# A change to a kernel

A Trainium2 kernel in Tile for eight cores. Each change is traced through the code before it is run; then its result is given, and at the end why.

## The inputs

From the reference program:

~~~python
kernel_name = 'mk_seq_postln_d1_jaxref_r4_9d5e8f'
~~~

The reference program's inputs, by name, type and shape, before any split over the cores:

~~~text
L0_attn_hidden_states: bfloat16 [1, 2048, 512]
L0_attn_Wq: bfloat16 [512, 2048]
L0_attn_bq: bfloat16 [2048]
L0_attn_Wcmp: bfloat16 [512, 1]
L0_attn_bcmp: bfloat16 [1]
L0_attn_Wk: bfloat16 [512, 128]
L0_attn_bk: bfloat16 [128]
L0_attn_Wv: bfloat16 [512, 128]
L0_attn_bv: bfloat16 [128]
L0_attn_Wlk: bfloat16 [512, 2048]
L0_attn_blk: bfloat16 [2048]
L0_attn_Wlv: bfloat16 [512, 2048]
L0_attn_blv: bfloat16 [2048]
L0_attn_qn_w: bfloat16 [128]
L0_attn_kn_w: bfloat16 [128]
L0_attn_Wo: bfloat16 [2048, 512]
L0_attn_bo: bfloat16 [512]
L0_ffn_gate_w: bfloat16 [16, 512]
L0_ffn_expert_bias: bfloat16 [16]
L0_ffn_w1: bfloat16 [16, 512, 352]
L0_ffn_w2: bfloat16 [16, 352, 512]
L0_ffn_w3: bfloat16 [16, 512, 352]
L0_ffn_sw1: bfloat16 [512, 704]
L0_ffn_sw2: bfloat16 [704, 512]
L0_ffn_sw3: bfloat16 [512, 704]
~~~

## The kernel

This version passes the check below.

~~~python
from concourse import mybir
import concourse.bass as bass
import numpy as np
import ml_dtypes
A = mybir.AluOpType
ACT = mybir.ActivationFunctionType
X = mybir.AxisListType.X
BF = mybir.dt.bfloat16
F = mybir.dt.float32
ALL = ("core_a", "core_b", "hbm")
RG = [list(range(8))]
NEG = -1e30
NT = 16
NA = 14
def input_shard_spec():
    col = (None, ALL)
    return {
        "L0_attn_Wq": col,
        "L0_attn_Wlk": col,
        "L0_attn_Wlv": col,
        "L0_attn_bq": (ALL,),
        "L0_attn_blk": (ALL,),
        "L0_attn_blv": (ALL,),
    }
def _tables():
    half = 32
    inv = 1.0 / 10000.0 ** (np.arange(half, dtype=np.float32) * np.float32(2.0 / 64))
    inv = inv.astype(np.float32)
    def cs(pos):
        ang = pos.astype(np.float32)[..., None] * inv
        c, s = np.cos(ang), np.sin(ang)
        cc = np.concatenate([c, c], -1)
        ss = np.concatenate([-s, s], -1)
        return cc, ss
    p = np.arange(128)[:, None]
    cc, ss = cs(np.arange(NT)[None, :] * 128 + p)
    ce, se = cs((np.arange(4)[None, :] * 128 + p + 1) * 4 - 1)
    return cc, ss, ce, se
def kernel(tc, ins, outs):
    nc = tc.nc
    out = outs[0][:]
    bf = ml_dtypes.bfloat16
    g = {k[3:]: v[:] for k, v in ins.items()}
    x = g["attn_hidden_states"][0]
    def inline(a, name):
        return nc.inline_tensor(np.ascontiguousarray(a), name=name)
    ccn, ssn, cen, sen = _tables()
    q_ = np.arange(128)[:, None]
    k_ = np.arange(128)[None, :]
    mprev = np.where(k_ >= q_, 0.0, NEG)
    mcur = np.where(k_ <= q_, 0.0, NEG)
    cmask = np.where(np.arange(32)[None, :] * 4 + 3 <= q_, 0.0, NEG)
    bmask = (q_ // 4 == np.arange(32)[None, :]).astype(np.float32)
    e0 = np.zeros((128, 128)); e0[0] = 1.0
    ident = np.eye(128)
    cb = np.concatenate([ident, 0.5 * ident, e0, mprev, mcur, cmask, bmask], 1).astype(bf)
    cb_d = inline(cb, "cb")
    tabd = inline(np.stack([ccn, ssn], 2).astype(np.float32), "tab")
    tabed = inline(np.stack([cen, sen], 2).astype(np.float32), "tabe")
    idf_d = inline(np.eye(128, dtype=np.float32), "idf")
    pid = nc.sync.partition_id()
    tt, ts = nc.vector.tensor_tensor, nc.vector.tensor_scalar
    def collective(o, i, **kw):
        with tc.collective(replica_groups=RG, shared_outs=[o], sems=1) as cc:
            (r,) = cc.sems
            n = cc.remote_dma_broadcast_einops(o, i, remote_sem=r, **kw)
            cc.wait_inc(r, n, acquire=[o])
    with (
        tc.sbuf_pool(name="keep", bufs=1) as K,
        tc.sbuf_pool(name="kwk", bufs=2) as KW,
        tc.tile_pool(name="dr", bufs=1, space=bass.MemoryType.DRAM) as DR,
        tc.psum_pool(name="ps", bufs=1) as PS,
    ):
        def pR(shape, dt=F):
            return PS.tile(shape, dt, tag="R", bufs=3, name="pR")
        def pS(shape, dt=F):
            return PS.tile(shape, dt, tag="S", bufs=2, name="pS")
        def pQ(shape, dt=F):
            return PS.tile(shape, dt, tag="Q", bufs=2, name="pQ")
        def pL(shape, dt=F):
            return PS.tile(shape, dt, tag="L", bufs=1, name="pL")
        cbt = K.tile([128, cb.shape[1]], BF, name="cbt")
        ide, idh, e0t = cbt[:, 0:128], cbt[:, 128:256], cbt[:, 256:384]
        mloc, cmk, bmk = cbt[:, 384:640], cbt[:, 640:672], cbt[:, 672:704]
        idf = K.tile([128, 128], F, name="idf")
        mhalf = K.tile([128, 8], F, name="mhalf")
        wo = K.tile([128, 16, 512], BF, name="wo")
        w1a = K.tile([128, 4, 2816], BF, name="w1a")
        w3a = K.tile([128, 4, 2816], BF, name="w3a")
        w2a = K.tile([128, NA, 512], BF, name="w2a")
        s1 = K.tile([128, 4, 704], BF, name="s1")
        s3 = K.tile([128, 4, 704], BF, name="s3")
        s2 = K.tile([128, 6, 512], BF, name="s2")
        rctx = [K.tile([128, 8, 256], BF, name=f"rctx{r}") for r in range(2)]
        xres = K.tile([128, 2, 512], BF, name="xres")
        bot = K.tile([128, 512], BF, name="bot")
        gw = K.tile([16, 512], BF, name="gw")
        gwT = K.tile([128, 4, 16], F, name="gwT")
        eb = K.tile([128, 16], BF, name="eb")
        x1, x1T, cwb = [], [], []
        def post_tiles(P, r):
            x1.append(P.tile([128, 512], F, name=f"x1_{r}"))
            x1T.append(P.tile([128, 4, 128], BF, name=f"x1T{r}"))
            cwb.append(P.tile([128, 16, 128], BF, name=f"cwb{r}"))
        post_tiles(K, 0)
        cwd = [DR.tile([16, 128], BF, name=f"cwd{r}") for r in range(2)]
        w2v = g["ffn_w2"].rearrange("e h d -> (e h) d").rearrange("(k p) d -> p k d", p=128)
        def layernorm(o, s):
            st6 = KW.tile([128, 6], F, tag="st6", name="st6")
            mv = KW.tile([128, 2], F, tag="mv", name="mv")
            rs = KW.tile([128, 1], F, tag="rs", name="rs")
            nc.vector.bn_stats(out=st6[:], in_=s)
            nc.vector.bn_aggr(out=mv[:], in_=st6[:])
            ts(out=rs[:], in0=mv[:, 1:2], scalar1=1e-5, scalar2=None, op0=A.add)
            nc.gpsimd.tensor_tensor(out=rs[:], in0=rs[:], in1=mhalf[:, 0:1], op=A.pow)
            ts(out=o, in0=s, scalar1=mv[:, 0:1], scalar2=rs[:], op0=A.subtract, op1=A.mult)
        def post(r):
            p = pR([128, 512]) if r else pQ([128, 512])
            for R_ in range(8):
                for h in range(2):
                    nc.tensor.matmul(p[:], lhsT=rctx[r][:, R_, 128 * h:128 * h + 128], rhs=wo[:, 2 * R_ + h], start=(R_ == 0 and h == 0), stop=False)
                if R_ % 2:
                    yield
            nc.tensor.matmul(p[:], lhsT=e0t, rhs=bot[:], start=False, stop=True)
            sres = KW.tile([128, 512], F, tag="sres", bufs=1, name="sres")
            tt(out=sres[:], in0=p[:], in1=xres[:, r], op=A.add)
            layernorm(x1[r][:], sres[:])
            yield
            pt = pR([128, 4, 128])
            for k in range(4):
                nc.tensor.transpose(pt[:, k], x1[r][:, 128 * k:128 * k + 128], idf[:])
            x1Tf = KW.tile([128, 4, 128], F, tag="x1Tf", bufs=1, name="x1Tf")
            nc.scalar.copy(out=x1T[r][:], in_=pt[:])
            nc.vector.tensor_copy(out=x1Tf[:], in_=pt[:])
            yield
            pg = pR([128, 16])
            for k in range(4):
                nc.tensor.matmul(pg[:], lhsT=x1Tf[:, k], rhs=gwT[:, k], start=(k == 0), stop=(k == 3))
            sc = KW.tile([128, 16], F, tag="sc", name="sc")
            ts(out=sc[:], in0=pg[:], scalar1=-80.0, scalar2=-1.0, op0=A.max, op1=A.mult)
            nc.scalar.activation(out=sc[:], in_=sc[:], func=ACT.Exp)
            ts(out=sc[:], in0=sc[:], scalar1=1.0, scalar2=None, op0=A.add)
            nc.vector.reciprocal(out=sc[:], in_=sc[:])
            sb = KW.tile([128, 16], F, tag="sb", name="sb")
            tt(out=sb[:], in0=sc[:], in1=eb[:], op=A.add)
            gp = KW.tile([128, 8], F, tag="gp", name="gp")
            nc.vector.memset(gp[:], NEG)
            nc.vector.reduce_max(out=gp[:, 0:4], in_=sb[:].rearrange("p (a b) -> p a b", b=4), axis=X)
            t8 = KW.tile([128, 8], F, tag="t8", name="t8")
            nc.vector.max(out=t8[:], in_=gp[:])
            gm = KW.tile([128, 4], F, tag="gm", name="gm")
            ts(out=gm[:], in0=gp[:, 0:4], scalar1=t8[:, 1:2], scalar2=None, op0=A.is_ge)
            ts(out=gm[:], in0=gm[:], scalar1=1e30, scalar2=NEG, op0=A.mult, op1=A.add)
            sb4 = sb[:].rearrange("p (a b) -> p a b", b=4)
            tt(out=sb4, in0=sb4, in1=gm[:].unsqueeze(2).to_broadcast([128, 4, 4]), op=A.add)
            t82 = KW.tile([128, 8], F, tag="t82", name="t82")
            nc.vector.max(out=t82[:], in_=sb[:])
            den = KW.tile([128, 1], F, tag="den", name="den")
            cw = KW.tile([128, 16], F, tag="cw", name="cw")
            nc.vector.scalar_tensor_tensor(out=cw[:], in0=sb[:], scalar=t82[:, 3:4], in1=sc[:], op0=A.is_ge, op1=A.mult, accum_out=den[:])
            nc.vector.reciprocal(out=den[:], in_=den[:])
            ts(out=cw[:], in0=cw[:], scalar1=den[:], scalar2=None, op0=A.mult)
            yield
            pcw = pR([16, 128])
            nc.tensor.transpose(pcw[:], cw[:], idf[:])
            cwT = KW.tile([16, 128], BF, tag="cwT", name="cwT")
            nc.vector.tensor_copy(out=cwT[:], in_=pcw[:])
            nc.sync.dma_start(out=cwd[r][:], in_=cwT[:])
            nc.sync.dma_start(out=cwb[r][:], in_=cwd[r][:].partition_broadcast(128))
        with (
            tc.sbuf_pool(name="att", bufs=1) as T,
            tc.sbuf_pool(name="wk", bufs=2) as W,
        ):
            wqkv = T.tile([128, 4, 768], BF, name="wqkv")
            wkv = T.tile([128, 4, 256], BF, name="wkv")
            wc = T.tile([128, 4, 1], BF, name="wc")
            brow = T.tile([128, 768 + 256], BF, name="brow")
            wn = T.tile([128, 2, 128], BF, name="wn")
            wn2 = T.tile([128, 2, 2, 64], F, name="wn2")
            ckT = T.tile([128, 512], BF, name="ckT")
            cv = T.tile([128, 4, 128], BF, name="cv")
            ctxT = [T.tile([128, 8, 256], BF, name=f"ctxT{r}") for r in range(2)]
            psp_bufs = [T.tile([128, 2, 512], BF, name=f"psp{i}") for i in range(2)]
            xv = x.rearrange("(t p) d -> p t d", p=128)
            xn, tabs, ft = [None] * 4, [None] * 4, [None] * NT
            def load_chunk(c):
                s4 = slice(4 * c, 4 * c + 4)
                xn[c] = W.tile([128, 4, 512], BF, tag="xn", bufs=2, name="xn")
                nc.sync.dma_start(out=xn[c][:], in_=xv[:, s4])
            def load_tab(c):
                tabs[c] = W.tile([128, 4, 2, 64], F, tag="tab", bufs=2, name="tab")
                nc.sync.dma_start(out=tabs[c][:], in_=tabd[:][:, 4 * c:4 * c + 4])
            nc.vector.memset(mhalf[:], -0.5)
            nc.gpsimd.memset(brow[:], 0.0)
            nc.scalar.dma_start(out=cbt[:], in_=cb_d[:])
            load_chunk(0)
            nc.scalar.dma_start(out=wc[:], in_=g["attn_Wcmp"].rearrange("(k p) o -> p k o", p=128))
            nc.scalar.dma_start(out=idf[:], in_=idf_d[:])
            for i, (n, w) in enumerate((("bq", "Wq"), ("blk", "Wlk"), ("blv", "Wlv"))):
                nc.sync.dma_start(out=wqkv[:, :, 256 * i:256 * i + 256], in_=g["attn_" + w].rearrange("(k p) d -> p k d", p=128))
            nc.scalar.dma_start(out=wn[:, 0], in_=g["attn_qn_w"].partition_broadcast(128))
            nc.scalar.dma_start(out=wn[:, 1], in_=g["attn_kn_w"].partition_broadcast(128))
            for i, n in enumerate(("bq", "blk", "blv")):
                nc.scalar.dma_start(out=brow[0:1, 256 * i:256 * i + 256], in_=g["attn_" + n].unsqueeze(0))
            load_tab(0)
            for i, n in enumerate(("k", "v")):
                nc.sync.dma_start(out=wkv[:, :, 128 * i:128 * i + 128], in_=g["attn_W" + n].rearrange("(k p) d -> p k d", p=128))
            for i, n in enumerate(("k", "v")):
                nc.sync.dma_start(out=brow[0:1, 768 + 128 * i:768 + 128 * i + 128], in_=g["attn_b" + n].unsqueeze(0))
            tabe = T.tile([128, 4, 2, 64], F, name="tabe")
            nc.sync.dma_start(out=tabe[:], in_=tabed[:])
            load_chunk(1)
            load_tab(1)
            nc.gpsimd.memset(bot[:], 0.0)
            for i in range(2):
                nc.gpsimd.tensor_copy(out=wn2[:, i, 0], in_=wn[:, i, 0:64])
                nc.gpsimd.tensor_copy(out=wn2[:, i, 1, 0:32], in_=wn[:, i, 32:64])
                nc.gpsimd.tensor_copy(out=wn2[:, i, 1, 32:64], in_=wn[:, i, 0:32])
            def fold(t):
                c, tl = t // 4, t % 4
                ft[t] = W.tile([128, 2, 2, 64], F, tag="ft", bufs=3, name="ft")
                nc.gpsimd.tensor_tensor(out=ft[t][:], in0=tabs[c][:, tl].unsqueeze(1).to_broadcast([128, 2, 2, 64]), in1=wn2[:], op=A.mult)
            xT = [None] * 4
            def load_late(i):
                if i == 0:
                    nc.sync.dma_start(out=bot[0:1, :], in_=g["attn_bo"].unsqueeze(0))
                    nc.sync.dma_start(out=eb[:], in_=g["ffn_expert_bias"].partition_broadcast(128))
                    nc.sync.dma_start(out=gw[:], in_=g["ffn_gate_w"])
                    nc.sync.dma_start(out=wo[:], in_=g["attn_Wo"].rearrange("(k p) d -> p k d", p=128))
                    nc.sync.dma_start(out=xres[:, 0], in_=x[bass.ds(pid * 128, 128), :])
                    nc.sync.dma_start(out=xres[:, 1], in_=x[bass.ds(pid * 128 + 1024, 128), :])
                elif i == 1:
                    nc.sync.dma_start(out=s1[:], in_=g["ffn_sw1"].rearrange("(k p) h -> p k h", p=128))
                    nc.sync.dma_start(out=s3[:], in_=g["ffn_sw3"].rearrange("(k p) h -> p k h", p=128))
                    nc.sync.dma_start(out=s2[:, 0:5], in_=g["ffn_sw2"][0:640].rearrange("(k p) d -> p k d", p=128))
                    nc.sync.dma_start(out=s2[0:64, 5], in_=g["ffn_sw2"][640:704])
                    for e in range(8):
                        for d, s in ((w1a, "ffn_w1"), (w3a, "ffn_w3")):
                            nc.sync.dma_start(out=d[:, :, 352 * e:352 * e + 352], in_=g[s][e].rearrange("(k p) h -> p k h", p=128))
                    nc.sync.dma_start(out=w2a[:], in_=w2v[:, 0:NA])
            def chunk(c):
                xT[c] = W.tile([128, 4, 512], BF, tag="xT", bufs=2, name="xT")
                for t2 in range(2):
                    p = pR([128, 4, 256], BF)
                    for i in range(2):
                        for k in range(4):
                            nc.tensor.transpose(p[:, k, 128 * i:128 * i + 128], xn[c][:, 2 * t2 + i, 128 * k:128 * k + 128], ide)
                    if t2 == 0 or c == 0:
                        nc.vector.tensor_copy(out=xT[c][:, :, 256 * t2:256 * t2 + 256], in_=p[:])
                    else:
                        nc.scalar.copy(out=xT[c][:, :, 256:512], in_=p[:])
                    if t2 == 0:
                        yield
            def compress(c):
                pl = pR([128, 4])
                for t in range(4):
                    for k in range(4):
                        nc.tensor.matmul(pl[:, t:t + 1], lhsT=xT[c][:, k, 128 * t:128 * t + 128], rhs=wc[:, k, :], start=(k == 0), stop=(k == 3))
                L = W.tile([128, 4], F, tag="L", name="L")
                nc.vector.tensor_copy(out=L[:], in_=pl[:])
                yield
                yield
                plt = pR([4, 128])
                nc.tensor.transpose(plt[:], L[:], idf[:])
                LT = W.tile([4, 32, 4], F, tag="LT", name="LT")
                mg = W.tile([4, 32], F, tag="mg", name="mg")
                v = plt[:].rearrange("p (a b) -> p a b", b=4)
                nc.vector.reduce_max(out=mg[:], in_=v, axis=X)
                tt(out=LT[:], in0=v, in1=mg[:].unsqueeze(2).to_broadcast([4, 32, 4]), op=A.subtract)
                nc.scalar.activation(out=LT[:], in_=LT[:], func=ACT.Exp)
                yield
                nc.vector.reduce_sum(out=mg[:], in_=LT[:], axis=X)
                nc.vector.reciprocal(out=mg[:], in_=mg[:])
                tt(out=LT[:], in0=LT[:], in1=mg[:].unsqueeze(2).to_broadcast([4, 32, 4]), op=A.mult)
                yield
                pw = pR([128, 4])
                nc.tensor.transpose(pw[:], LT[:].rearrange("p a b -> p (a b)"), idf[0:4, 0:4])
                wt = W.tile([128, 4], F, tag="wt", name="wt")
                nc.vector.tensor_copy(out=wt[:], in_=pw[:])
                Ws = W.tile([128, 4, 32], BF, tag="Ws", name="Ws")
                tt(out=Ws[:], in0=bmk.unsqueeze(1).to_broadcast([128, 4, 32]), in1=wt[:].unsqueeze(2).to_broadcast([128, 4, 32]), op=A.mult)
                yield
                yield
                pe = pR([128, 4, 128])
                for k in range(4):
                    for t in range(4):
                        nc.tensor.matmul(pe[:, k, 32 * t:32 * t + 32], lhsT=xn[c][:, t, 128 * k:128 * k + 128], rhs=Ws[:, t, :], start=True, stop=True)
                ET = W.tile([128, 4, 128], BF, tag="ET", name="ET")
                nc.scalar.copy(out=ET[:], in_=pe[:])
                yield
                yield
                p = pR([128, 256])
                for k in range(4):
                    nc.tensor.matmul(p[:], lhsT=ET[:, k], rhs=wkv[:, k, :], start=(k == 0), stop=False)
                nc.tensor.matmul(p[:], lhsT=e0t, rhs=brow[:, 768:1024], start=False, stop=True)
                sE = W.tile([128, 1], F, tag="sE", name="sE")
                j = W.tile([128, 128], BF, tag="junk", name="junk")
                nc.scalar.activation(out=j[:], in_=p[:, 0:128], func=ACT.Square, accum_out=sE[:])
                AE = W.tile([128, 64], F, tag="AE", name="AE")
                BE = W.tile([128, 64], F, tag="BE", name="BE")
                AEb = W.tile([128, 128], BF, tag="AEb", name="AEb")
                if c == 0:
                    tt(out=tabe[:], in0=tabe[:], in1=wn2[:, 1].unsqueeze(1).to_broadcast([128, 4, 2, 64]), op=A.mult)
                tt(out=AE[:], in0=p[:, 0:64], in1=tabe[:, c, 0], op=A.mult)
                tt(out=BE[:, 0:32], in0=p[:, 32:64], in1=tabe[:, c, 1, 0:32], op=A.mult)
                tt(out=BE[:, 32:64], in0=p[:, 0:32], in1=tabe[:, c, 1, 32:64], op=A.mult)
                tt(out=AEb[:, 0:64], in0=AE[:], in1=BE[:], op=A.add)
                tt(out=AEb[:, 64:128], in0=p[:, 64:128], in1=wn[:, 1, 64:128], op=A.mult)
                nc.scalar.copy(out=cv[:, c], in_=p[:, 128:256])
                nc.gpsimd.tensor_scalar(out=sE[:], in0=sE[:], scalar1=1.0 / 128, scalar2=1e-6, op0=A.mult, op1=A.add)
                nc.gpsimd.tensor_tensor(out=sE[:], in0=sE[:], in1=mhalf[:, 0:1], op=A.pow)
                dgE = W.tile([128, 128], BF, tag="dgE", name="dgE")
                nc.gpsimd.tensor_tensor(out=dgE[:], in0=ide, in1=sE[:].to_broadcast([128, 128]), op=A.mult)
                yield
                yield
                p2 = pR([128, 128])
                nc.tensor.matmul(p2[:], lhsT=AEb[:], rhs=dgE[:], start=True, stop=True)
                nc.scalar.copy(out=ckT[:, 128 * c:128 * c + 128], in_=p2[:])
            def gate_t():
                p = pR([128, 4, 16], BF)
                for k in range(4):
                    nc.tensor.transpose(p[:, k], gw[:, 128 * k:128 * k + 128], cbt[0:16, 0:16])
                nc.vector.tensor_copy(out=gwT[:], in_=p[:])
                yield
            qk = [None] * NT
            vv = [None] * NT
            st_ = {}
            def prepA(t):
                c, tl = t // 4, t % 4
                tk = slice(128 * tl, 128 * tl + 128)
                pq = pQ([128, 4, 128])
                for k in range(4):
                    nc.tensor.matmul(pq[:], lhsT=xT[c][:, k, tk], rhs=wqkv[:, k, 0:512], start=(k == 0), stop=False)
                nc.tensor.matmul(pq[:], lhsT=e0t, rhs=brow[:, 0:512], start=False, stop=True)
                pv = pL([128, 2, 128])
                for k in range(4):
                    nc.tensor.matmul(pv[:], lhsT=xT[c][:, k, tk], rhs=wqkv[:, k, 512:768], start=(k == 0), stop=False)
                nc.tensor.matmul(pv[:], lhsT=e0t, rhs=brow[:, 512:768], start=False, stop=True)
                st_["A", t] = (pq, pv)
            def square(t):
                pq, pv = st_["A", t]
                ss = W.tile([128, 4], F, tag="ss", bufs=2, name="ss")
                for i in range(4):
                    j = W.tile([128, 128], BF, tag="junk", name="junk")
                    nc.scalar.activation(out=j[:], in_=pq[:, i], func=ACT.Square, accum_out=ss[:, i:i + 1])
                vv[t] = W.tile([128, 2, 128], BF, tag="vv", bufs=7, name="vv")
                nc.scalar.copy(out=vv[t][:], in_=pv[:])
                st_["Q", t] = ss
            def rinv(t):
                ss = st_.pop(("Q", t))
                ts(out=ss[:, 0:2], in0=ss[:, 0:2], scalar1=128e-6, scalar2=None, op0=A.add)
                ts(out=ss[:, 2:4], in0=ss[:, 2:4], scalar1=1.0 / 128, scalar2=1e-6, op0=A.mult, op1=A.add)
                rr = W.tile([128, 4], F, tag="rr", name="rr")
                nc.gpsimd.tensor_tensor(out=rr[:], in0=ss[:], in1=mhalf[:, 0:4], op=A.pow)
                dg = W.tile([128, 4, 128], BF, tag="dg", bufs=3, name="dg")
                nc.gpsimd.tensor_tensor(out=dg[:], in0=ide.unsqueeze(1).to_broadcast([128, 4, 128]), in1=rr[:].unsqueeze(2).to_broadcast([128, 4, 128]), op=A.mult)
                st_["D", t] = dg
            def rope(t):
                pq, _ = st_.pop(("A", t))
                Aq = W.tile([128, 4, 64], F, tag="Aq", name="Aq")
                Bq = W.tile([128, 4, 64], F, tag="Bq", name="Bq")
                Ab = W.tile([128, 4, 128], BF, tag="Ab", bufs=3, name="Ab")
                P4 = pq[:].rearrange("p (a b) d -> p a b d", a=2)
                Cs, Ss = ft[t][:, :, 0], ft[t][:, :, 1]
                B4 = Bq[:].rearrange("p (a b) d -> p a b d", a=2)
                A4 = Aq[:].rearrange("p (a b) d -> p a b d", a=2)
                Ab4 = Ab[:].rearrange("p (a b) d -> p a b d", a=2)
                tt(out=A4, in0=P4[:, :, :, 0:64], in1=Cs.unsqueeze(2).to_broadcast([128, 2, 2, 64]), op=A.mult)
                tt(out=B4[:, :, :, 0:32], in0=P4[:, :, :, 32:64], in1=Ss[:, :, 0:32].unsqueeze(2).to_broadcast([128, 2, 2, 32]), op=A.mult)
                tt(out=B4[:, :, :, 32:64], in0=P4[:, :, :, 0:32], in1=Ss[:, :, 32:64].unsqueeze(2).to_broadcast([128, 2, 2, 32]), op=A.mult)
                tt(out=Ab4[:, :, :, 64:128], in0=P4[:, :, :, 64:128], in1=wn[:, :, 64:128].unsqueeze(2).to_broadcast([128, 2, 2, 64]), op=A.mult)
                nc.gpsimd.tensor_tensor(out=Ab[:, :, 0:64], in0=Aq[:], in1=Bq[:], op=A.add)
                st_["B", t] = Ab
            def prepB(t):
                Ab, dg = st_.pop(("B", t)), st_.pop(("D", t))
                pt = pR([128, 4, 128])
                for i in range(4):
                    nc.tensor.matmul(pt[:, i], lhsT=Ab[:, i], rhs=dg[:, i], start=True, stop=True)
                qk[t] = W.tile([128, 4, 128], BF, tag="qk", bufs=4, name="qk")
                nc.scalar.copy(out=qk[t][:], in_=pt[:])
            def score(t):
                Wd = 32 * (t + 1)
                lo = 0 if t > 0 else 1
                st = W.tile([128, 4], F, tag="st", bufs=3, name="st")
                psl = pL([128, 2, 256])
                for h in range(2):
                    nc.tensor.matmul(psl[:, h, 128 * lo:256], lhsT=ide, rhs=mloc[:, 128 * lo:256], start=True, stop=False)
                    if t > 0:
                        nc.tensor.matmul(psl[:, h, 0:128], lhsT=qk[t][:, h], rhs=qk[t - 1][:, 2 + h], start=False, stop=False)
                    nc.tensor.matmul(psl[:, h, 128:256], lhsT=qk[t][:, h], rhs=qk[t][:, 2 + h], start=False, stop=True)
                nml = W.tile([128, 2], F, tag="nml", name="nml")
                nc.vector.reduce_max(out=nml[:], in_=psl[:, :, 128 * lo:256], axis=X, negate=True)
                if Wd <= 256:
                    ps_ = pS([128, 2, 256])
                    pss = [ps_[:, h, 0:Wd] for h in range(2)]
                else:
                    pss = [pS([128, 512])[:, 0:Wd] for h in range(2)]
                for h in range(2):
                    nc.tensor.matmul(pss[h], lhsT=qk[t][:, h], rhs=ckT[:, 0:Wd], start=True, stop=False)
                    nc.tensor.matmul(pss[h][:, Wd - 32:Wd], lhsT=ide, rhs=cmk, start=False, stop=True)
                Pl = W.tile([128, 2, 256], BF, tag="Pl", name="Pl")
                for h in range(2):
                    nc.scalar.activation(out=Pl[:, h, 128 * lo:256], in_=psl[:, h, 128 * lo:256], func=ACT.Exp, bias=nml[:, h:h + 1], accum_out=st[:, h:h + 1])
                tv = W.tile([128, 2, 8], F, tag="tv", name="tv")
                nms = W.tile([128, 2], F, tag="nms", name="nms")
                for h in range(2):
                    nc.vector.max(out=tv[:, h], in_=pss[h])
                ts(out=nms[:], in0=tv[:, :, 0], scalar1=-1e29, scalar2=-1.0, op0=A.max, op1=A.mult)
                es = W.tile([128, 2, 512], BF, tag="es", name="es")
                st_["S", t] = (st, pss, tv, nms, es, Pl)
            def exps(t):
                st, pss, tv, nms, es, Pl = st_["S", t]
                Wd = 32 * (t + 1)
                for h in range(2):
                    nc.scalar.activation(out=es[:, h, 0:Wd], in_=pss[h], func=ACT.Exp, bias=nms[:, h:h + 1])
            def select(t):
                st, pss, tv, nms, es, Pl = st_.pop(("S", t))
                Wd = 32 * (t + 1)
                Ps = psp_bufs[t % 2]
                for h in range(2):
                    nc.vector.scalar_tensor_tensor(out=Ps[:, h, 0:Wd], in0=pss[h], scalar=tv[:, h, 7:8], in1=es[:, h, 0:Wd], op0=A.is_ge, op1=A.mult, accum_out=st[:, 2 + h:3 + h])
                ts(out=st[:], in0=st[:], scalar1=1e-9, scalar2=None, op0=A.max)
                rc = W.tile([128, 4], F, tag="rc", name="rc")
                nc.vector.reciprocal(out=rc[:], in_=st[:])
                dg = W.tile([128, 4, 128], BF, tag="dga", name="dga")
                nc.gpsimd.tensor_tensor(out=dg[:], in0=idh.unsqueeze(1).to_broadcast([128, 4, 128]), in1=rc[:].unsqueeze(2).to_broadcast([128, 4, 128]), op=A.mult)
                st_["P", t] = (Pl, Ps, dg)
            def trans(t):
                Pl, Ps, dg = st_.pop(("P", t))
                nb = (32 * (t + 1) + 127) // 128
                lo = 0 if t > 0 else 1
                ptl = pR([128, 2, 2, 128])
                for h in range(2):
                    for b in range(lo, 2):
                        nc.tensor.matmul(ptl[:, h, b], lhsT=Pl[:, h, 128 * b:128 * b + 128], rhs=dg[:, h], start=True, stop=True)
                if nb <= 2:
                    p_ = pR([128, 2, 2, 128])
                    pts = [p_[:, 0], p_[:, 1]]
                else:
                    p_ = None
                    pts = [pR([128, 4, 128]) for h in range(2)]
                for h in range(2):
                    for b in range(nb):
                        nc.tensor.matmul(pts[h][:, b], lhsT=Ps[:, h, 128 * b:128 * b + 128], rhs=dg[:, 2 + h], start=True, stop=True)
                st_["C", t] = (ptl, p_, pts)
            def tcopy(t):
                ptl, p_, pts = st_.pop(("C", t))
                nb = (32 * (t + 1) + 127) // 128
                lo = 0 if t > 0 else 1
                PTl = W.tile([128, 2, 2, 128], BF, tag="PTl", name="PTl")
                PTs = W.tile([128, 2, 4, 128], BF, tag="PTs", name="PTs")
                nc.scalar.copy(out=PTl[:, :, lo:2], in_=ptl[:, :, lo:2])
                if nb <= 2:
                    nc.vector.tensor_copy(out=PTs[:, :, 0:nb], in_=p_[:, :, 0:nb])
                else:
                    nc.vector.tensor_copy(out=PTs[:, 0, 0:nb], in_=pts[0][:, 0:nb])
                    nc.scalar.copy(out=PTs[:, 1, 0:nb], in_=pts[1][:, 0:nb])
                st_["T", t] = (PTl, PTs)
            def pv_(t):
                PTl, PTs = st_.pop(("T", t))
                nb = (32 * (t + 1) + 127) // 128
                lo = 0 if t > 0 else 1
                pc = pR([128, 2, 128])
                for h in range(2):
                    ops = [(vv[t - 1 + b][:, h], PTl[:, h, b]) for b in range(lo, 2)]
                    ops += [(cv[:, b], PTs[:, h, b]) for b in range(nb)]
                    for i, (l, r) in enumerate(ops):
                        nc.tensor.matmul(pc[:, h], lhsT=l, rhs=r, start=(i == 0), stop=(i == len(ops) - 1))
                nc.scalar.copy(out=ctxT[t // 8][:, t % 8], in_=pc[:].rearrange("p a b -> p (a b)"))
            starts = {9: [gate_t], 11: [lambda: post(0)]}
            for c in range(1, 4):
                starts.setdefault(4 * c - 7, []).append(lambda c=c: compress(c))
            active = []
            com0 = compress(0)
            def side():
                for a_ in list(active):
                    if next(a_, StopIteration) is StopIteration:
                        active.remove(a_)
            def ok(t):
                return 0 <= t < NT
            with tc.manual_schedule(engines={mybir.EngineType.PE, mybir.EngineType.Activation, mybir.EngineType.DVE, mybir.EngineType.Pool}):
                for _ in chunk(0):
                    pass
                for _ in range(4):
                    next(com0)
                chs = [None, chunk(1), chunk(2), chunk(3)]
                for s in range(-4, NT + 1):
                    active += [f() for f in starts.get(s, [])]
                    if s in (0, 4):
                        load_tab(s // 4 + 2)
                    if s in (0, 3):
                        load_late(s // 3)
                    if s in (-2, 2):
                        load_chunk(s // 4 + 3)
                    if s == -4:
                        for b in psp_bufs:
                            nc.gpsimd.memset(b[:], 0.0)
                    if s == 9:
                        collective(rctx[0][:], ctxT[0][:], rearrange="R P S F -> S P R F")
                    if ok(s + 3):
                        rinv(s + 3)
                    if ok(s - 1):
                        tcopy(s - 1)
                    if ok(s + 1):
                        score(s + 1)
                    side()
                    if ok(s + 2):
                        prepB(s + 2)
                    if s > 11:
                        side()
                    if ok(s + 1):
                        exps(s + 1)
                    if ok(s + 3):
                        rope(s + 3)
                    if ok(s + 4):
                        fold(s + 4)
                        prepA(s + 4)
                        square(s + 4)
                    if s < -1:
                        for _ in range(3):
                            next(com0, None)
                    for c in range(1, 4):
                        if s in (max(4 * c - 9, -4), 4 * c - 8):
                            next(chs[c], None)
                            if s == -4:
                                next(chs[c], None)
                    if ok(s - 1):
                        pv_(s - 1)
                    if ok(s + 1):
                        select(s + 1)
                    if ok(s):
                        trans(s)
                    if s < 11:
                        side()
                while active:
                    side()
                collective(rctx[1][:], ctxT[1][:], rearrange="R P S F -> S P R F")
        with (
            tc.sbuf_pool(name="ffn", bufs=1) as T,
            tc.sbuf_pool(name="fwk", bufs=2) as W,
        ):
            post_tiles(T, 1)
            w2b = T.tile([128, 44 - NA, 512], BF, name="w2b")
            w1b = T.tile([128, 4, 2816], BF, name="w1b")
            w3b = T.tile([128, 4, 2816], BF, name="w3b")
            og = [wo[:, 8 * r:8 * r + 8, :] for r in range(2)]
            yo = [T.tile([128, 512], BF, name=f"yo{r}") for r in range(2)]
            def lw2(a, b):
                nc.sync.dma_start(out=w2b[:, a - NA:b - NA], in_=w2v[:, a:b])
            lw2(14, 18)
            lw2(18, 22)
            for e in range(8):
                for d, s in ((w1b, "ffn_w1"), (w3b, "ffn_w3")):
                    nc.sync.dma_start(out=d[:, :, 352 * e:352 * e + 352], in_=g[s][8 + e].rearrange("(k p) h -> p k h", p=128))
                if e % 2 == 0:
                    a = 22 + 11 * e // 4
                    b = 22 + 11 * (e + 2) // 4
                    lw2(a, b)
            tiles = [("s", j, 64 if j == 5 else 128) for j in range(6)] + [("e", j, 128) for j in range(44)]
            batches = [tiles[0:4], tiles[4:6]] + [tiles[6 + 4 * i:10 + 4 * i] for i in range(11)]
            def cw_regions(j0, n):
                res = []
                for j in range(j0, j0 + n):
                    a = 128 * j
                    while a < 128 * j + 128:
                        e = a // 352
                        b = min(352 * (e + 1), 128 * j + 128)
                        if a == 128 * j and b == a + 128 and res and res[-1][2] == e and res[-1][1] == (0, 128) and res[-1][0][1] == j - j0:
                            res[-1][0][1] += 1
                        else:
                            lo_, hi_ = a - 128 * j, b - 128 * j
                            for c0_, c1_ in ([(32, 64), (64, 128)] if lo_ == 32 else [(lo_, hi_)]):
                                res.append(([j - j0, j - j0 + 1], (c0_, c1_), e))
                        a = b
                return res
            def ffn(r, hook):
                py = pL([128, 512])
                pend = None
                def second(bt, hh, first, last):
                    for i, (kd, j, m) in enumerate(bt):
                        w = s2[0:m, j] if kd == "s" else (w2a[:, j] if j < NA else w2b[:, j - NA])
                        nc.tensor.matmul(py[:], lhsT=hh[0:m, i], rhs=w, start=(first and i == 0), stop=(last and i == len(bt) - 1))
                for bi, bt in enumerate(batches):
                    n = len(bt)
                    pa, pb = pS([128, 4, 128]), pQ([128, 4, 128])
                    for i, (kd, j, m) in enumerate(bt):
                        wa, wb, off = (s1, s3, 0) if kd == "s" else (w1a, w3a, 0) if j < 22 else (w1b, w3b, 22)
                        c0 = 128 * (j - off)
                        for w, pp in ((wa, pa), (wb, pb)):
                            for k in range(4):
                                nc.tensor.matmul(pp[0:m, i], lhsT=w[:, k, c0:c0 + m], rhs=x1T[r][:, k], start=(k == 0), stop=(k == 3))
                    sa = W.tile([128, 4, 128], BF, tag="sa", name="sa")
                    hh = W.tile([128, 4, 128], BF, tag="hh", bufs=3, name="hh")
                    regs = [(slice(0, 128), slice(0, n))] if bt[-1][2] == 128 else [(slice(0, 128), slice(0, n - 1)), (slice(0, 64), slice(n - 1, n))]
                    for a, b in regs:
                        nc.scalar.activation(out=sa[a, b], in_=pa[a, b], func=ACT.Silu)
                        tt(out=hh[a, b], in0=pb[a, b], in1=sa[a, b], op=A.mult)
                    if bt[0][0] == "e":
                        for (ta, tb), (pa_, pb_), e in cw_regions(bt[0][1], n):
                            v = hh[pa_:pb_, ta:tb]
                            tt(out=v, in0=v, in1=cwb[r][pa_:pb_, e].unsqueeze(1).to_broadcast([pb_ - pa_, tb - ta, 128]), op=A.mult)
                    if pend is not None:
                        second(*pend, first=(bi == 1), last=False)
                    pend = (bt, hh)
                    if hook is not None and bi >= 2:
                        next(hook, None)
                second(*pend, first=False, last=True)
                s = KW.tile([128, 512], F, tag="sres", bufs=1, name="sres")
                tt(out=s[:], in0=py[:], in1=x1[r][:], op=A.add)
                layernorm(yo[r][:], s[:])
            def store(r):
                collective(og[r], yo[r][:], repeat="R P F -> S P R F")
                nc.sync.dma_start(out=out[0, 1024 * r:1024 * r + 1024].rearrange("(c p) d -> p c d", p=128), in_=og[r])
            hook = post(1)
            ffn(0, hook)
            for _ in hook:
                pass
            store(0)
            ffn(1, None)
            store(1)
~~~

## The check

Each version is built for the chip and then run in the instruction-level simulator with its race detector on. The run must end, and the outputs must be finite and agree with the reference within bounds. A version can fail by a data race, a semaphore race, a deadlock, NaN or inf, wrong values, a read of memory that it has not written, or a refusal by the build. The simulator fills memory that was never written with NaN and refuses most reads of bytes that still belong to an earlier tile. Tile gives a tile its slot at its first write; tiles of one tag take their slots in the order in which the code first writes them, while other ready work may be reordered; a deadlock over slots is found when the kernel is built.

## Change 1, to the kernel above

~~~diff
--- before.py
+++ after.py
@@ -11,7 +11,7 @@
 RG = [list(range(8))]
 NEG = -1e30
 NT = 16
-NA = 14
+NA = 10
 def input_shard_spec():
     col = (None, ALL)
     return {
@@ -105,7 +105,7 @@
         post_tiles(K, 0)
         cwd = [DR.tile([16, 128], BF, name=f"cwd{r}") for r in range(2)]
         w2v = g["ffn_w2"].rearrange("e h d -> (e h) d").rearrange("(k p) d -> p k d", p=128)
-        def layernorm(o, s):
+        def ln_stats(s):
             st6 = KW.tile([128, 6], F, tag="st6", name="st6")
             mv = KW.tile([128, 2], F, tag="mv", name="mv")
             rs = KW.tile([128, 1], F, tag="rs", name="rs")
@@ -113,18 +113,22 @@
             nc.vector.bn_aggr(out=mv[:], in_=st6[:])
             ts(out=rs[:], in0=mv[:, 1:2], scalar1=1e-5, scalar2=None, op0=A.add)
             nc.gpsimd.tensor_tensor(out=rs[:], in0=rs[:], in1=mhalf[:, 0:1], op=A.pow)
+            return mv, rs
+        def ln_apply(o, s, mv, rs):
             ts(out=o, in0=s, scalar1=mv[:, 0:1], scalar2=rs[:], op0=A.subtract, op1=A.mult)
         def post(r):
             p = pR([128, 512]) if r else pQ([128, 512])
             for R_ in range(8):
                 for h in range(2):
                     nc.tensor.matmul(p[:], lhsT=rctx[r][:, R_, 128 * h:128 * h + 128], rhs=wo[:, 2 * R_ + h], start=(R_ == 0 and h == 0), stop=False)
-                if R_ % 2:
+                if R_ in (2, 5):
                     yield
             nc.tensor.matmul(p[:], lhsT=e0t, rhs=bot[:], start=False, stop=True)
             sres = KW.tile([128, 512], F, tag="sres", bufs=1, name="sres")
             tt(out=sres[:], in0=p[:], in1=xres[:, r], op=A.add)
-            layernorm(x1[r][:], sres[:])
+            mv, rs = ln_stats(sres[:])
+            yield
+            ln_apply(x1[r][:], sres[:], mv, rs)
             yield
             pt = pR([128, 4, 128])
             for k in range(4):
@@ -137,10 +141,9 @@
             for k in range(4):
                 nc.tensor.matmul(pg[:], lhsT=x1Tf[:, k], rhs=gwT[:, k], start=(k == 0), stop=(k == 3))
             sc = KW.tile([128, 16], F, tag="sc", name="sc")
-            ts(out=sc[:], in0=pg[:], scalar1=-80.0, scalar2=-1.0, op0=A.max, op1=A.mult)
-            nc.scalar.activation(out=sc[:], in_=sc[:], func=ACT.Exp)
-            ts(out=sc[:], in0=sc[:], scalar1=1.0, scalar2=None, op0=A.add)
-            nc.vector.reciprocal(out=sc[:], in_=sc[:])
+            nc.scalar.activation(out=sc[:], in_=pg[:], func=ACT.Tanh, scale=0.5)
+            yield
+            ts(out=sc[:], in0=sc[:], scalar1=0.5, scalar2=0.5, op0=A.mult, op1=A.add)
             sb = KW.tile([128, 16], F, tag="sb", name="sb")
             tt(out=sb[:], in0=sc[:], in1=eb[:], op=A.add)
             gp = KW.tile([128, 8], F, tag="gp", name="gp")
@@ -167,6 +170,61 @@
             nc.vector.tensor_copy(out=cwT[:], in_=pcw[:])
             nc.sync.dma_start(out=cwd[r][:], in_=cwT[:])
             nc.sync.dma_start(out=cwb[r][:], in_=cwd[r][:].partition_broadcast(128))
+        tiles = [("s", j, 64 if j == 5 else 128) for j in range(6)] + [("e", j, 128) for j in range(44)]
+        shared_b = [tiles[0:4], tiles[4:6]]
+        expert_b = [tiles[6 + 4 * i:10 + 4 * i] for i in range(11)]
+        late = {}
+        def cw_regions(j0, n):
+            res = []
+            for j in range(j0, j0 + n):
+                a = 128 * j
+                while a < 128 * j + 128:
+                    e = a // 352
+                    b = min(352 * (e + 1), 128 * j + 128)
+                    if a == 128 * j and b == a + 128 and res and res[-1][2] == e and res[-1][1] == (0, 128) and res[-1][0][1] == j - j0:
+                        res[-1][0][1] += 1
+                    else:
+                        lo_, hi_ = a - 128 * j, b - 128 * j
+                        for c0_, c1_ in ([(32, 64), (64, 128)] if lo_ == 32 else [(lo_, hi_)]):
+                            res.append(([j - j0, j - j0 + 1], (c0_, c1_), e))
+                    a = b
+            return res
+        def ffn(r, batches):
+            py = pL([128, 512])
+            pend = None
+            def second(bt, hh, first, last):
+                for i, (kd, j, m) in enumerate(bt):
+                    w = s2[0:m, j] if kd == "s" else (w2a[:, j] if j < NA else late["w2b"][:, j - NA])
+                    nc.tensor.matmul(py[:], lhsT=hh[0:m, i], rhs=w, start=(first and i == 0), stop=(last and i == len(bt) - 1))
+            for bi, bt in enumerate(batches):
+                n = len(bt)
+                pa, pb = pS([128, 4, 128]), pQ([128, 4, 128])
+                for i, (kd, j, m) in enumerate(bt):
+                    wa, wb, off = (s1, s3, 0) if kd == "s" else (w1a, w3a, 0) if j < 22 else (late["w1b"], late["w3b"], 22)
+                    c0 = 128 * (j - off)
+                    for w, pp in ((wa, pa), (wb, pb)):
+                        for k in range(4):
+                            nc.tensor.matmul(pp[0:m, i], lhsT=w[:, k, c0:c0 + m], rhs=x1T[r][:, k], start=(k == 0), stop=(k == 3))
+                sa = KW.tile([128, 4, 128], BF, tag="sa", name="sa")
+                hh = KW.tile([128, 4, 128], BF, tag="hh", bufs=3, name="hh")
+                regs = [(slice(0, 128), slice(0, n))] if bt[-1][2] == 128 else [(slice(0, 128), slice(0, n - 1)), (slice(0, 64), slice(n - 1, n))]
+                for a, b in regs:
+                    nc.scalar.activation(out=sa[a, b], in_=pa[a, b], func=ACT.Silu)
+                    tt(out=hh[a, b], in0=pb[a, b], in1=sa[a, b], op=A.mult)
+                if bt[0][0] == "e":
+                    for (ta, tb), (pa_, pb_), e in cw_regions(bt[0][1], n):
+                        v = hh[pa_:pb_, ta:tb]
+                        tt(out=v, in0=v, in1=cwb[r][pa_:pb_, e].unsqueeze(1).to_broadcast([pb_ - pa_, tb - ta, 128]), op=A.mult)
+                if pend is not None:
+                    second(*pend, first=(bi == 1), last=False)
+                pend = (bt, hh)
+                yield
+            second(*pend, first=False, last=True)
+            s = KW.tile([128, 512], F, tag="sres", bufs=1, name="sres")
+            tt(out=s[:], in0=py[:], in1=x1[r][:], op=A.add)
+            mv, rs = ln_stats(s[:])
+            for i in range(2):
+                ln_apply(late["yo"][r][:, i], s[:, 256 * i:256 * i + 256], mv, rs)
         with (
             tc.sbuf_pool(name="att", bufs=1) as T,
             tc.sbuf_pool(name="wk", bufs=2) as W,
@@ -194,10 +252,10 @@
             nc.gpsimd.memset(brow[:], 0.0)
             nc.scalar.dma_start(out=cbt[:], in_=cb_d[:])
             load_chunk(0)
+            for i, w, q in ((0, "Wq", nc.sync), (1, "Wlk", nc.scalar), (2, "Wlv", nc.sync)):
+                q.dma_start(out=wqkv[:, :, 256 * i:256 * i + 256], in_=g["attn_" + w].rearrange("(k p) d -> p k d", p=128))
             nc.scalar.dma_start(out=wc[:], in_=g["attn_Wcmp"].rearrange("(k p) o -> p k o", p=128))
             nc.scalar.dma_start(out=idf[:], in_=idf_d[:])
-            for i, (n, w) in enumerate((("bq", "Wq"), ("blk", "Wlk"), ("blv", "Wlv"))):
-                nc.sync.dma_start(out=wqkv[:, :, 256 * i:256 * i + 256], in_=g["attn_" + w].rearrange("(k p) d -> p k d", p=128))
             nc.scalar.dma_start(out=wn[:, 0], in_=g["attn_qn_w"].partition_broadcast(128))
             nc.scalar.dma_start(out=wn[:, 1], in_=g["attn_kn_w"].partition_broadcast(128))
             for i, n in enumerate(("bq", "blk", "blv")):
@@ -467,9 +525,15 @@
                     for i, (l, r) in enumerate(ops):
                         nc.tensor.matmul(pc[:, h], lhsT=l, rhs=r, start=(i == 0), stop=(i == len(ops) - 1))
                 nc.scalar.copy(out=ctxT[t // 8][:, t % 8], in_=pc[:].rearrange("p a b -> p (a b)"))
-            starts = {9: [gate_t], 11: [lambda: post(0)]}
-            for c in range(1, 4):
+            starts = {8: [gate_t]}
+            po0 = post(0)
+            f0 = ffn(0, shared_b + expert_b)
+            calls = {(11, 1): [po0], (12, 0): [po0], (12, 1): [po0], (13, 0): [po0], (13, 1): [po0], (14, 0): [po0], (14, 1): [po0], (15, 0): [f0], (15, 1): [po0, f0], (16, 1): [f0]}
+            for c in range(2, 4):
                 starts.setdefault(4 * c - 7, []).append(lambda c=c: compress(c))
+            com1 = compress(1)
+            for k, n_ in (((0, 0), 2), ((0, 1), 1), ((1, 0), 2), ((1, 1), 2), ((2, 0), 2), ((2, 1), 2)):
+                calls[k] = [com1] * n_
             active = []
             com0 = compress(0)
             def side():
@@ -506,8 +570,8 @@
                     side()
                     if ok(s + 2):
                         prepB(s + 2)
-                    if s > 11:
-                        side()
+                    for g_ in calls.get((s, 0), ()):
+                        next(g_, None)
                     if ok(s + 1):
                         exps(s + 1)
                     if ok(s + 3):
@@ -520,35 +584,33 @@
                         for _ in range(3):
                             next(com0, None)
                     for c in range(1, 4):
-                        if s in (max(4 * c - 9, -4), 4 * c - 8):
+                        if s in ((-2, -1) if c == 1 else (4 * c - 9, 4 * c - 8)):
                             next(chs[c], None)
-                            if s == -4:
-                                next(chs[c], None)
                     if ok(s - 1):
                         pv_(s - 1)
                     if ok(s + 1):
                         select(s + 1)
                     if ok(s):
                         trans(s)
-                    if s < 11:
-                        side()
+                    side()
+                    for g_ in calls.get((s, 1), ()):
+                        next(g_, None)
                 while active:
                     side()
                 collective(rctx[1][:], ctxT[1][:], rearrange="R P S F -> S P R F")
         with (
             tc.sbuf_pool(name="ffn", bufs=1) as T,
-            tc.sbuf_pool(name="fwk", bufs=2) as W,
         ):
             post_tiles(T, 1)
             w2b = T.tile([128, 44 - NA, 512], BF, name="w2b")
             w1b = T.tile([128, 4, 2816], BF, name="w1b")
             w3b = T.tile([128, 4, 2816], BF, name="w3b")
-            og = [wo[:, 8 * r:8 * r + 8, :] for r in range(2)]
-            yo = [T.tile([128, 512], BF, name=f"yo{r}") for r in range(2)]
+            og = [wo[:, 8 * r:8 * r + 8, :].rearrange("p (h c) (b d) -> p h (c b) d", h=2, b=2) for r in range(2)]
+            yo = [T.tile([128, 2, 256], BF, name=f"yo{r}") for r in range(2)]
             def lw2(a, b):
                 nc.sync.dma_start(out=w2b[:, a - NA:b - NA], in_=w2v[:, a:b])
-            lw2(14, 18)
-            lw2(18, 22)
+            lw2(10, 16)
+            lw2(16, 22)
             for e in range(8):
                 for d, s in ((w1b, "ffn_w1"), (w3b, "ffn_w3")):
                     nc.sync.dma_start(out=d[:, :, 352 * e:352 * e + 352], in_=g[s][8 + e].rearrange("(k p) h -> p k h", p=128))
@@ -556,65 +618,22 @@
                     a = 22 + 11 * e // 4
                     b = 22 + 11 * (e + 2) // 4
                     lw2(a, b)
-            tiles = [("s", j, 64 if j == 5 else 128) for j in range(6)] + [("e", j, 128) for j in range(44)]
-            batches = [tiles[0:4], tiles[4:6]] + [tiles[6 + 4 * i:10 + 4 * i] for i in range(11)]
-            def cw_regions(j0, n):
-                res = []
-                for j in range(j0, j0 + n):
-                    a = 128 * j
-                    while a < 128 * j + 128:
-                        e = a // 352
-                        b = min(352 * (e + 1), 128 * j + 128)
-                        if a == 128 * j and b == a + 128 and res and res[-1][2] == e and res[-1][1] == (0, 128) and res[-1][0][1] == j - j0:
-                            res[-1][0][1] += 1
-                        else:
-                            lo_, hi_ = a - 128 * j, b - 128 * j
-                            for c0_, c1_ in ([(32, 64), (64, 128)] if lo_ == 32 else [(lo_, hi_)]):
-                                res.append(([j - j0, j - j0 + 1], (c0_, c1_), e))
-                        a = b
-                return res
-            def ffn(r, hook):
-                py = pL([128, 512])
-                pend = None
-                def second(bt, hh, first, last):
-                    for i, (kd, j, m) in enumerate(bt):
-                        w = s2[0:m, j] if kd == "s" else (w2a[:, j] if j < NA else w2b[:, j - NA])
-                        nc.tensor.matmul(py[:], lhsT=hh[0:m, i], rhs=w, start=(first and i == 0), stop=(last and i == len(bt) - 1))
-                for bi, bt in enumerate(batches):
-                    n = len(bt)
-                    pa, pb = pS([128, 4, 128]), pQ([128, 4, 128])
-                    for i, (kd, j, m) in enumerate(bt):
-                        wa, wb, off = (s1, s3, 0) if kd == "s" else (w1a, w3a, 0) if j < 22 else (w1b, w3b, 22)
-                        c0 = 128 * (j - off)
-                        for w, pp in ((wa, pa), (wb, pb)):
-                            for k in range(4):
-                                nc.tensor.matmul(pp[0:m, i], lhsT=w[:, k, c0:c0 + m], rhs=x1T[r][:, k], start=(k == 0), stop=(k == 3))
-                    sa = W.tile([128, 4, 128], BF, tag="sa", name="sa")
-                    hh = W.tile([128, 4, 128], BF, tag="hh", bufs=3, name="hh")
-                    regs = [(slice(0, 128), slice(0, n))] if bt[-1][2] == 128 else [(slice(0, 128), slice(0, n - 1)), (slice(0, 64), slice(n - 1, n))]
-                    for a, b in regs:
-                        nc.scalar.activation(out=sa[a, b], in_=pa[a, b], func=ACT.Silu)
-                        tt(out=hh[a, b], in0=pb[a, b], in1=sa[a, b], op=A.mult)
-                    if bt[0][0] == "e":
-                        for (ta, tb), (pa_, pb_), e in cw_regions(bt[0][1], n):
-                            v = hh[pa_:pb_, ta:tb]
-                            tt(out=v, in0=v, in1=cwb[r][pa_:pb_, e].unsqueeze(1).to_broadcast([pb_ - pa_, tb - ta, 128]), op=A.mult)
-                    if pend is not None:
-                        second(*pend, first=(bi == 1), last=False)
-                    pend = (bt, hh)
-                    if hook is not None and bi >= 2:
-                        next(hook, None)
-                second(*pend, first=False, last=True)
-                s = KW.tile([128, 512], F, tag="sres", bufs=1, name="sres")
-                tt(out=s[:], in0=py[:], in1=x1[r][:], op=A.add)
-                layernorm(yo[r][:], s[:])
+            late.update(w1b=w1b, w3b=w3b, w2b=w2b, yo=yo)
             def store(r):
-                collective(og[r], yo[r][:], repeat="R P F -> S P R F")
-                nc.sync.dma_start(out=out[0, 1024 * r:1024 * r + 1024].rearrange("(c p) d -> p c d", p=128), in_=og[r])
+                o2 = [og[r][:, i] for i in range(2)]
+                with tc.collective(replica_groups=RG, shared_outs=o2, sems=2) as cc:
+                    for i in range(2):
+                        n = cc.remote_dma_broadcast_einops(o2[i], yo[r][:, i], remote_sem=cc.sems[i], repeat="R P F -> S P R F")
+                        cc.wait_inc(cc.sems[i], n, acquire=[o2[i]])
+                for i in range(2):
+                    nc.sync.dma_start(out=out[0, 1024 * r:1024 * r + 1024, 256 * i:256 * i + 256].rearrange("(c p) d -> p c d", p=128), in_=o2[i])
             hook = post(1)
-            ffn(0, hook)
+            for i, _ in enumerate(f0):
+                if i >= 2:
+                    next(hook, None)
             for _ in hook:
                 pass
             store(0)
-            ffn(1, None)
+            for _ in ffn(1, expert_b + shared_b):
+                pass
             store(1)
~~~

### Trace

1. The diff, in order.
- `NA` 14 to 10: `w2a` shrinks, `w2b` grows, `lw2` bounds move.
- `layernorm` splits into `ln_stats` and `ln_apply`.
- `post`: yields after `R_` 2 and 5, after `ln_stats`, after `ln_apply` and after a new Tanh; the tags R, Q and `sres` are touched.
- `tiles`, `cw_regions` and `ffn` move up. `ffn` becomes a generator using tags L, S and Q; `sa` and `hh` move from `fwk` to `KW`.
- The order and queues of the `wqkv` DMAs change.
- `starts` and `calls`: `gate_t` at 8, `compress(1)` and `post(0)` and `ffn(0)` called from a table.
- Loop: the middle `side()` is replaced by `calls (s, 0)`; the last `side()` runs for every s and is followed by `calls (s, 1)`; `chs[1]` moves to -2 and -1.
- Tail: `og` views, `yo` halves, two-semaphore `store`, shared tiles last in `ffn(1)`.

2. Space. `K`: cbt 1408, idf 512, mhalf 32, wo 16384, w1a and w3a 45056, w2a 10240, s1 and s3 11264, s2 6144, rctx 8192, xres 2048, bot and gw 2048, gwT and eb 288, post tiles 7168: 110784. `KW`: 5504 plus sa 2048 and hh 3072: 10624. Attention `T`: 28192. Attention `W`: 62944. The total is 212544 bytes. The Trainium skill's SBUF page leaves about 208 KiB, roughly 212,800 bytes, so fewer than about 300 bytes remain. The last phase is 121408 + 7168 + 34816 + 45056 + 2048 = 210496. Both fit, the first narrowly.

3. `w2a` and `w2b`. `w2a` loads `w2v[:, 0:NA]`, tiles 0 to 9; `lw2(10, 16)` and `lw2(16, 22)` fill `w2b` 0 to 11; the e loop fills 22 to 43. `j - NA` reaches 33 in 34 slots. It closes.

4. `late` before its writer? Inside attention `f0` gets three calls: (15,0), (15,1), (16,1). They cover the two shared batches and expert tiles 0 to 3, which read `w1a`, `w3a`, and `second` reads only `s2`. Names in `late` are first used after `late.update`. It closes. `cwb[0]` is written by the DMA of `post(0)`'s final call at (15,1), ahead of the expert batch at (16,1).

5. `compress(1)`. It has 10 yields, so 11 calls; the table gives 2+1+2+2+2+2 = 11, ending at (2,1). `score(4)` at s=3 is the first to read `ckT[128:256]`. Its seventh segment, which reads `xn[1]`, is at (1,1), before `load_chunk(3)` at s=2 takes that slot. `chunk(1)` writes `xT[1]` at s=-2 and -1; `prepA(4)` reads it at s=0. `chunk(2)` takes the slot of `xT[0]` after `prepA(3)` in s=-1. These close.

6. Tags L, S, Q for `ffn(0)`. The last `score(15)`, `exps(15)` and `select(15)` are at s=14, so S and L are free at (15,0). For Q, `rope(14)` in s=11 frees a slot before `post(0)` takes one at (11,1); `rope(15)` at s=12 and the `sres` add at (12,1) free both. It closes.

7. Tag R, three slots. Which R tiles are alive at `calls (s, 1)`? That point follows `trans(s)`. For t=13, nb = (448 + 127) // 128 = 4, so `ptl = pR([128, 2, 2, 128])` is one tile and `pts = [pR([128, 4, 128]) for h in range(2)]` two more. All three slots are taken, and their only readers are the copies of `tcopy(13)`, issued at s=14. From s=8 on (nb ≥ 3) this holds each step. Before the change the last `side()` stopped at s=11, and for s=8 to 10 it met segments 8 and 10 of `compress(3)`, which write no R tile.

8. The segments of `post(0)` by hand.
- (11,1): `R_` 0 to 2.
- (12,0): `R_` 3 to 5.
- (12,1): `R_` 6 and 7, `bot`, `sres`, `ln_stats`.
- (13,0): `ln_apply`.
- (13,1): `pt = pR([128, 4, 128])`, four transposes, `nc.scalar.copy(out=x1T[r][:], in_=pt[:])`, `nc.vector.tensor_copy(out=x1Tf[:], in_=pt[:])`.
- (14,0): `pg` and Tanh.
- (14,1): routing up to `cw`.
- (15,1): `pcw = pR([16, 128])`.
Segments five and eight each write a fresh R tile after `trans(13)` and `trans(15)`.

9. Can `pt` get a slot? Its first write, on PE, needs one of `ptl`, `pts[0]`, `pts[1]` of t=13 to be released. `ptl` and `pts[1]` are released by `nc.scalar.copy` in `tcopy(13)`, and `pts[0]` by `nc.vector.tensor_copy` there. All of this lies inside `tc.manual_schedule(engines={PE, Activation, DVE, Pool})`, taken as keeping those engines in written order. On Activation the copy out of `pt` stands before both `tcopy(13)` copies; on DVE the `x1Tf` copy stands before the `pts[0]` copy. The transposes wait for `tcopy(13)`; `tcopy(13)` stands behind copies that wait for the transposes. The cycle closes on both engines. The Trainium skill's PSUM page states that ScalarE and VectorE queues are strict FIFO, so the chip would not step around it either.

10. Could an older R tile free a slot? `pc` of `pv_(12)` and `pt` of `prepB(15)` in s=13 are copied earlier in that step, and `trans(13)` then takes all three slots. None is left. The body of `manual_schedule` is not printed; only a reordering inside it would dissolve the cycle. (15,1) repeats the same shape with `pcw`: the DVE copy to `cwT` precedes `tcopy(15)` on DVE, though there the ACT copies could still release a slot unless an ACT instruction of the second `f0` batch waits.

11. Remaining places. Tanh with `scale=0.5`, then 0.5 and 0.5, equals the sigmoid; ScalarE may read PSUM. `gate_t` at s=8 writes R in the first `side()`, after `tcopy(7)`. `og` merges c (stride 512) with b (stride 256) into eight runs of 256, legal. `store` gives each half its own semaphore and wait. `post(1)` gets eight calls, i=2 to 9, for its eight segments, so its `sres` is finished before `f0` writes its own. These close.

12. Weighing. Step 9's cycle follows from slot counts and written order, on every schedule that keeps that order, and is met while building, ahead of any value. Nothing else found is a fault; the narrow margin of step 2 is the next risk. The forecast is a deadlock over the R slots between `pt` at (13,1) and `tcopy(13)`.

Verdict before the run: it deadlocks (chance of passing: 17 in 100).

### Result

The version deadlocked.

~~~text
concourse.bass_interp.DeadlockException: Deadlock detected!
Tile pR_2237 (needed by I-2238, InstMatmult from kernel.py::135) is waiting for a slot of tag 'R' of pool 'ps' (bufs=3); all of that tag's slots are held by pR_2222, pR_2227, pR_2228.
If the tiles on a line above must be live at the same time, raise bufs= for their tag or give some of them another tag.
Core 0, ins I-2239, InstMatmult from kernel.py::135 deadlocked waiting for instruction I-2238, InstMatmult from kernel.py::135 to start in instruction I-2239
Core 0, ins I-2240, InstMatmult from kernel.py::135 deadlocked waiting for instruction I-2239, InstMatmult from kernel.py::135 to start in instruction I-2240
Core 0, ins I-2243, InstTensorCopy from kernel.py::137 deadlocked waiting for instruction I-2240, InstMatmult from kernel.py::135 to complete in instruction I-2243
Core 0, ins I-2243, InstTensorCopy from kernel.py::137 deadlocked waiting for instruction I-2239, InstMatmult from kernel.py::135 to complete in instruction I-2243
Core 0, ins I-2243, InstTensorCopy from kernel.py::137 deadlocked waiting for instruction I-2238, InstMatmult 
~~~

## Trying a fix

Step 9 found it: `pR_2237` is `pt` at (13,1), its transpose I-2238 waits, and holders `pR_2222`, `pR_2227`, `pR_2228` are likely `trans(13)`'s tiles. I-2243 is the `x1Tf` copy; the message is cut there. Both R-writing calls, `pcw` at (15,1) too, belong before their `trans`.

~~~diff
--- before.py
+++ after.py
@@ -529,5 +529,5 @@
             po0 = post(0)
             f0 = ffn(0, shared_b + expert_b)
-            calls = {(11, 1): [po0], (12, 0): [po0], (12, 1): [po0], (13, 0): [po0], (13, 1): [po0], (14, 0): [po0], (14, 1): [po0], (15, 0): [f0], (15, 1): [po0, f0], (16, 1): [f0]}
+            calls = {(11, 1): [po0], (12, 0): [po0], (12, 1): [po0], (13, 0): [po0, po0], (14, 0): [po0], (14, 1): [po0], (15, 0): [po0, f0], (15, 1): [f0], (16, 1): [f0]}
             for c in range(2, 4):
                 starts.setdefault(4 * c - 7, []).append(lambda c=c: compress(c))
~~~

All eight `post(0)` segments remain. `pt`, `pg` and `pcw` now follow `tcopy(12)`, `tcopy(13)` and `tcopy(14)` and precede the next `trans`, so every earlier R tile has its readers written first. After `trans`, from s=8 on, only segments without an R tile remain. No tile grows. The risks left are a fault hidden behind the first: the narrow margin of step 2, the two-semaphore `store`, or the `ffn(0)` calls. Each closed when traced, so a pass is likely. Chance of passing: 85 in 100.

The patched version passed the check.

The run confirms that `pt` and `pcw`, called before `trans`, end the deadlock for the check; the patched version was not run on a chip. The try calls I-2243 "the `x1Tf` copy", but "kernel.py::137", two lines below the transpose, is `nc.scalar.copy`. Naming the holders was a guess. It gives up the separate call between `ln_apply` and `pt`. Moving `pcw` was not tested alone.

## Why change 1 failed

Tag R has three slots, and from s=8 on `trans(s)` takes all of them; their readers are written in `tcopy(s)`, one step later. With written order kept on PE, Activation and DVE, a segment that writes an R tile between `trans(s)` and `tcopy(s)` deadlocks when every copy of `tcopy(s)` stands behind an instruction that waits for that tile. `pt` does so, since it is copied out on both Activation and DVE. In the original kernel the last `side()`, after `trans(s)`, ran only while s < 11, and for s > 11 `post(0)` advanced before `trans(s)`, after `tcopy(s - 1)`.

On a chip. The build stops while the instructions are being ordered, so no program exists and nothing reaches a chip.

The trace in hindsight. The forecast was right, and steps 9 and 10 decided it for `pt`. Step 9 took written order on the listed engines as a guess, since the body of `manual_schedule` is left out; the result supports it here.

Step 10 left `pcw` conditional. The printed code closes that: in `(15, 1): [po0, f0]` the Silu of the second batch waits for matmuls behind the `pcw` transpose on PE, and `tcopy(15)` stands behind that Silu on Activation and behind the `cwT` copy on DVE. That second cycle was not run alone; the patched version calls `pcw` at (15, 0), before `trans(15)`. The narrow margin of step 2 is unchanged in the patched version, which passed.

To carry over. When a generator's segments are moved within a hand-ordered loop, count at each new call point which slots of the tag are held, and whether every instruction that could free one is written behind an instruction on its engine that waits for the new tile.
